# A change to a kernel

A Trainium2 kernel in Tile. Each change is traced through the code before it is run; then its result is given, and at the end why.

## The inputs

From the reference program:

~~~python
kernel_name = 'mk_conv_attn_hybrid_d4_conv_nchw96_3f3673'
~~~

The reference program's inputs, by name, type and shape:

~~~text
x: float32 [4, 96, 64, 64]
L0_conv_Win: float32 [192, 96]
L0_conv_conv_w: float32 [192, 1, 3, 3]
L0_conv_conv_b: float32 [192]
L0_conv_sel_w: float32 [4, 38, 192]
L0_conv_dt_w: float32 [4, 192, 6]
L0_conv_dt_b: float32 [4, 192]
L0_conv_A_logs: float32 [768, 16]
L0_conv_Ds: float32 [768]
L0_conv_ln_g: float32 [192]
L0_conv_ln_b: float32 [192]
L0_conv_Wout: float32 [96, 192]
L1_conv_w1: float32 [576, 96]
L1_conv_g1: float32 [576]
L1_conv_b1: float32 [576]
L1_conv_m1: float32 [576]
L1_conv_v1: float32 [576]
L1_conv_wd: float32 [576, 1, 3, 3]
L1_conv_gd: float32 [576]
L1_conv_bd: float32 [576]
L1_conv_md: float32 [576]
L1_conv_vd: float32 [576]
L1_conv_w2: float32 [96, 576]
L1_conv_g2: float32 [96]
L1_conv_b2: float32 [96]
L1_conv_m2: float32 [96]
L1_conv_v2: float32 [96]
L2_attn_w1: float32 [192, 96]
L2_attn_bn1_gamma: float32 [192]
L2_attn_bn1_beta: float32 [192]
L2_attn_bn1_mean: float32 [192]
L2_attn_bn1_var: float32 [192]
L2_attn_r: float32 [192, 192]
L2_attn_i: float32 [192, 192]
L2_attn_rb: float32 [192]
L2_attn_ib: float32 [192]
L2_attn_w2: float32 [96, 192]
L2_attn_bn2_gamma: float32 [96]
L2_attn_bn2_beta: float32 [96]
L2_attn_bn2_mean: float32 [96]
L2_attn_bn2_var: float32 [96]
L2_ffn_W1: float32 [384, 96]
L2_ffn_b1: float32 [384]
L2_ffn_W2: float32 [96, 384]
L2_ffn_b2: float32 [96]
L3_attn_Wqkv: float32 [96, 288]
L3_attn_bqkv: float32 [288]
L3_attn_Wff: float32 [96, 96]
L3_attn_bff: float32 [96]
L3_ffn_W1: float32 [384, 96]
L3_ffn_b1: float32 [384]
L3_ffn_W2: float32 [96, 384]
L3_ffn_b2: float32 [96]
~~~

## The kernel

This version passes the check below. Parts that the changes do not touch are left out, as marked.

~~~python
from contextlib import ExitStack
import numpy as np
import concourse.bass as bass
import concourse.tile as tile
from concourse import mybir
from concourse._compat import with_exitstack
F32 = mybir.dt.float32
F16 = mybir.dt.float16
F8 = mybir.dt.float8e5
AF = mybir.ActivationFunctionType
ALU = mybir.AluOpType
AX = mybir.AxisListType
PSUM = bass.MemoryType.PSUM
B, C, H, W = 4, 96, 64, 64
L = H * W
K, NS, R, DI = 4, 16, 6, 192
NE = R + 2 * NS
HID, NT1 = 576, 5
FF = 4 * C
CH = 512
NCH = L // CH
RPC = CH // W
NTOK = L // 128
NI, NJ = DI // 32, NS // 4
NE1 = NE + 1
POOL_C = (2, 5, 9, 12, 16, 19, 23)
ROWS1 = [128, 128, 128, 128, 64]
PE_CONV = (0, 1)
COLS = [
    ("convb_a", 1), ("convb_b", 1), ("ds_a", 4), ("ds_b", 4),
    ("lng_a", 1), ("lng_b", 1), ("lnb_a", 1), ("lnb_b", 1), ("alog", 96),
    ("g1", 5), ("b1", 5), ("m1", 5), ("v1", 5), ("gd", 5), ("bd", 5), ("md", 5), ("vd", 5),
    ("wd", 45), ("g2", 1), ("b2", 1), ("m2", 1), ("v2", 1),
    ("bn2_g", 1), ("bn2_b", 1), ("bn2_m", 1), ("bn2_v", 1),
    ("f2_b1", 3), ("f2_b2", 1), ("f3_b1", 3), ("f3_b2", 1), ("bff", 1),
]
ROWS = [
    ("convw", 9 * DI), ("g2", C), ("v2", C),
# ... lines 39 to 46 stand in the diff
        out[name] = slice(at, at + n)
        at += n
    return out, at
COL, NCOL = _offsets(COLS)
ROW, NROW = _offsets(ROWS)
CA, NCA = _offsets(CST_A)
CB, NCB = _offsets(CST_B)
@with_exitstack
def hybrid_kernel(ctx: ExitStack, tc: tile.TileContext, a: dict):
    nc = tc.nc
    mm = nc.tensor.matmul
    act = nc.scalar.activation
    x_mid = tc.dram_tile([B, C, L], F32, name="x_mid")
    small = ctx.enter_context(tc.tile_pool(name="small", bufs=1))
    cols = small.tile([128, NCOL], F32, name="cols")
    nc.sync.dma_start(cols, a["cols"])
    def col(name, i=0, rows=slice(0, 128)):
        at = COL[name].start + i
        return cols[rows, at : at + 1]
    def load_row(pool, name, parts, out=None):
        t = pool.tile([parts, ROW[name].stop - ROW[name].start], F32, name=f"row_{name}") if out is None else out
        nc.sync.dma_start(t, a["rows"][:, ROW[name]].partition_broadcast(parts))
        return t
    def rsqrt(out, var, eps):
# ... lines 71 to 76 stand in the diff
        rsqrt(s, v, eps)
        nc.vector.tensor_mul(s, s, g)
        nc.vector.tensor_mul(t, m, s)
        nc.vector.tensor_sub(t, b, t)
        return s, t
    with tc.tile_pool(name="ca", bufs=1) as ca, tc.tile_pool(name="xa", bufs=1) as xa, tc.tile_pool(
        name="psa", bufs=2, space=PSUM
    ) as psa, tc.tile_pool(name="dr", bufs=3, space=bass.MemoryType.DRAM) as dr:
        def bank(tag, bufs=None):
            return psa.tile([128, CH], F32, name=f"ps_{tag}", tag=tag, bufs=bufs)
# ... lines 87 to 111 stand in the diff
        ds_a = ca.tile([128, 1], F32, name="ds_a")
        ds_b = ca.tile([64, 1], F32, name="ds_b")
        nc.vector.reduce_sum(ds_a, cols[:, COL["ds_a"]], axis=AX.X)
        nc.vector.reduce_sum(ds_b, cols[:64, COL["ds_b"]], axis=AX.X)
        wo_a = ca.tile([128, C], F32, name="wo_a")
# ... lines 117 to 126 stand in the diff
        nc.vector.tensor_copy(wout_bias, p[:C, 0:1])
        nc.vector.tensor_scalar(wo_a, wo_a, col("lng_a"), None, ALU.mult)
        nc.vector.tensor_scalar(wo_b, wo_b, col("lng_b", rows=slice(0, 64)), None, ALU.mult)
# ... lines 130 to 137 stand in the diff
        with tc.tile_pool(name="prep_a", bufs=1) as pp:
            g2r, v2r = load_row(pp, "g2", 128), load_row(pp, "v2", 128)
            rsqrt(v2r, v2r, 1e-5)
            nc.vector.tensor_mul(v2r, v2r, g2r)
            nc.vector.tensor_mul(w2, w2, v2r.unsqueeze(1).to_broadcast([128, NT1, C]))
        def group_norm(xt, xp, wk):
            st = wk.tile([C, NCH, nc.vector.BN_STATS_DIM], F32, name="gn_st")
            for c in range(NCH):
                nc.vector.bn_stats(st[:, c, :], xt[:, c * CH : (c + 1) * CH])
            mv = wk.tile([C, 2], F32, name="gn_mv")
            nc.vector.bn_aggr(mv, st.rearrange("p c s -> p (c s)"))
            grp = cst[:C, CA["grp"]]
            gm = wk.tile([C, 4], F32, name="gn_g")
            p = bank("mm")
            mm(p[:C, 0:1], lhsT=grp, rhs=mv[:, 0:1], start=True, stop=True)
            nc.vector.tensor_copy(gm[:, 0:1], p[:C, 0:1])
            nc.vector.tensor_sub(gm[:, 1:2], mv[:, 0:1], gm[:, 0:1])
            nc.vector.scalar_tensor_tensor(gm[:, 1:2], gm[:, 1:2], gm[:, 1:2], mv[:, 1:2], ALU.mult, ALU.add)
            p = bank("mm")
# ... lines 157 to 165 stand in the diff
            nc.gpsimd.memset(t[:, 0, :], 0.0)
            nc.gpsimd.memset(t[:, H + 1, :], 0.0)
            nc.gpsimd.memset(t[:, 1 : H + 1, 0:1], 0.0)
            nc.gpsimd.memset(t[:, 1 : H + 1, W + 1 : W + 2], 0.0)
# ... lines 170 to 194 stand in the diff
                        scan_chunks(ua, ub, ya, yb, wk)
                    scan_output(xt, ya, yb, wk)
        def split(t):
            return t.rearrange("p (a b) -> p a b", a=RPC)
        def view(t, k, c):
            if k % 2 == 0:
                return split(t[:, c * CH : (c + 1) * CH])
            return t.rearrange("p (h w) -> p w h", h=H)[:, c * RPC : (c + 1) * RPC, :]
        def scan_chunks(ua, ub, ya, yb, wk):
            steps = [(k, n, NCH - 1 - n if k >= 2 else n) for k in range(K) for n in range(NCH)]
            def prepare(at):
                k, _, c = steps[at]
                p = bank("mm")
                mm(p[:NE], lhsT=sel_a[:, k, :], rhs=view(ua, k, c), start=True, stop=False)
                mm(p[:NE], lhsT=sel_b[:, k, :], rhs=view(ub, k, c), start=False, stop=True)
                xd = xds[at % 2]
                nc.scalar.copy(xd[:NE], p[:NE])
                bc = dr.tile([2 * NS, CH], F32, name="dram_bc")
                nc.sync.dma_start(bc, xd[: 2 * NS])
                delta = dr.tile([DI, CH], F32, name="dram_delta")
                du = dr.tile([DI, CH], F32, name="dram_du")
# ... lines 216 to 222 stand in the diff
                    act(z, z, AF.Ln, bias=1.0)
# ... lines 224 to 230 stand in the diff
            def load_states(s, j):
                for name, at in (("B", 4 * j), ("C", NS + 4 * j)):
                    t = wk.tile([128, CH], F32, name=f"rep_{name}", bufs=5)
                    nc.sync.dma_start(t, s["bc"][at : at + 4].unsqueeze(0).to_broadcast([32, 4, CH]))
                    s[name][j] = t
            def load_channels(s, i):
                for name, of in (("d", "delta"), ("g", "du")):
                    t = wk.tile([128, CH], F32, name=f"rep_{name}", bufs=9)
                    src = s[of][32 * i : 32 * i + 32].unsqueeze(1).to_broadcast([32, 4, CH])
                    nc.sync.dma_start(t, src)
                    s[name][i] = t
            def first_loads(s):
                load_states(s, 0)
# ... lines 244 to 252 left out
            for at, (k, n, c) in enumerate(steps):
                nxt = None
                if at + 1 < len(steps):
                    nxt = prepare(at + 1)
                    first_loads(nxt)
                order = slice(None, None, -1) if k >= 2 else slice(None)
                end = 0 if k >= 2 else CH - 1
                after = wk.tile([128, NI * NJ], F32, name="state") if n < NCH - 1 else None
                y01, y2 = bank("y01", 1), bank("y2", 1)
                for j in range(NJ):
                    for i in range(NI):
# ... lines 264 to 266 left out
                        da = bank("da")
                        act(da, cur["d"][i], AF.Exp, scale=aneg[:, av : av + 1])
                        db = wk.tile([128, CH], F32, name="db", bufs=3)
                        nc.gpsimd.tensor_mul(db, cur["g"][i], cur["B"][j])
                        h = wk.tile([128, CH], F32, name="hs") if pool_c else bank("h")
                        nc.vector.tensor_tensor_scan(
                            h[:, order], da[:, order], db[:, order],
                            0.0 if n == 0 else before[:, t : t + 1], ALU.mult, ALU.add,
                        )
                        if after is not None:
                            nc.scalar.copy(after[:, t : t + 1], h[:, end : end + 1])
                        hc = wk.tile([128, CH], F32, name="hc", bufs=3)
                        (nc.gpsimd if pool_c else nc.vector).tensor_mul(hc, h, cur["C"][j])
                        y = y01 if i < 4 else y2
                        q = 32 * (i % 4)
                        mm(y[q : q + 32], lhsT=cst[:, CA["stack"]], rhs=hc, start=j == 0, stop=j == NJ - 1)
                        if nxt is not None and j == NJ - 1 and i < NI // 2:
                            load_channels(nxt, NI // 2 + i)
                    if nxt is not None and j < NJ - 1:
# ... lines 286 to 295 stand in the diff
                for out, lo, hi in ((pa, 0, 128), (pb[:64], 128, DI)):
# ... lines 297 to 328 stand in the diff
                for t in PE_CONV:
                    diag[t] = hp.tile([128, 9, 128], F32, name=f"diag{t}")
                    wd = cols[:, COL["wd"].start + 9 * t : COL["wd"].start + 9 * t + 9]
                    nc.vector.tensor_mul(
                        diag[t], ident.unsqueeze(1).to_broadcast([128, 9, 128]),
                        wd.unsqueeze(2).to_broadcast([128, 9, 128]),
                    )
                h1 = []
                for t, rows in enumerate(ROWS1):
                    h = hp.tile([rows, H + 2, W + 2], F32, name=f"h1_{t}")
                    border(h)
                    h1.append(h)
                for c in range(NCH):
                    for t, rows in enumerate(ROWS1):
                        p = bank("da")
                        mm(p[:rows], lhsT=w1[:, t * 128 : t * 128 + rows], rhs=xt[:, c * CH : (c + 1) * CH],
                           start=True, stop=True)
                        act(h1[t][:, 1 + c * RPC : 1 + (c + 1) * RPC, 1 : W + 1],
                            p[:rows].rearrange("p (a b) -> p a b", a=RPC), AF.Relu,
                            bias=t1[:rows, t : t + 1], scale=s1[:rows, t : t + 1])
                for c in range(NCH):
                    h2 = []
                    for t, rows in enumerate(ROWS1):
                        def tap(i):
                            dy, dx = divmod(i, 3)
                            return h1[t][:, c * RPC + dy : c * RPC + dy + RPC, dx : dx + W]
                        if t in PE_CONV:
                            src = bank("h")
                            for i in range(9):
                                mm(src, lhsT=diag[t][:, i, :], rhs=tap(i), start=i == 0, stop=i == 8)
                        else:
                            src = wk.tile([rows, CH], F32, name="acc")
                            acc = src.rearrange("p (a b) -> p a b", a=RPC)
                            nc.vector.tensor_scalar(acc, tap(0), col("wd", 9 * t, slice(0, rows)), None, ALU.mult)
                            for i in range(1, 9):
                                nc.vector.scalar_tensor_tensor(
                                    acc, tap(i), col("wd", 9 * t + i, slice(0, rows)), acc, ALU.mult, ALU.add
                                )
                        h = wk.tile([rows, CH], F32, name=f"h2_{t}", bufs=2)
                        act(h, src[:rows], AF.Relu, bias=td[:rows, t : t + 1], scale=sd[:rows, t : t + 1])
                        h2.append(h)
                    po = bank("mm")
                    for t, rows in enumerate(ROWS1):
# ... lines 372 to 400 stand in the diff
        with tc.tile_pool(name="prep", bufs=1) as pp:
            w1t = pp.tile([C, DI], F32, name="w1t")
            nc.sync.dma_start(w1t, a["wa1_t"])
# ... lines 404 to 425 stand in the diff
                nc.sync.dma_start(w2f, a[f"{n}_w2_t"])
                nc.vector.tensor_copy(wq1, w1f, saturate=False)
                nc.vector.tensor_copy(wq2, w2f, saturate=False)
                at = COL[f"{n}_b1"].start
# ... lines 430 to 466 stand in the diff
            (nc.vector.tensor_copy if turn[0] else nc.scalar.copy)(out, src)
        def spectral(xt):
            layer_norm(xt, xn)
            for hh in range(2):
                hs = slice(hh * C, (hh + 1) * C)
                d = big.tile([128, C, 64], F32, name="d", tag="big")
                tok = xn.rearrange("p (a b) -> p b a", b=64)
                for g in range(16):
                    p = bank()
                    for e in range(4):
                        for s in (0, 64):
                            mm(p[s : s + 64, e * C : (e + 1) * C], lhsT=tok[:, g * 4 + e, :], rhs=wa1[:, hs],
                               start=True, stop=True)
                    nc.vector.scalar_tensor_tensor(
                        d[:, :, g * 4 : g * 4 + 4].rearrange("p h n -> p n h"),
# ... lines 482 to 487 stand in the diff
                    for e in range(8):
                        for s in (0, 64):
                            mm(p[s : s + 64, e * 64 : (e + 1) * 64], lhsT=d[:, g * 8 + e, :], rhs=r1[:, s : s + 64],
                               start=True, stop=True)
                    evacuate(z[:, :, g * 8 : g * 8 + 8].rearrange("p k h -> p h k"),
                             p.rearrange("p (h k) -> p h k", h=8))
                f = big.tile([128, C, 64], F32, name="f", tag="big")
                for g in range(16):
# ... lines 496 to 503 stand in the diff
                for g in range(C // 8):
                    p = bank()
                    for e in range(8):
                        for s in (0, 64):
                            mm(p[s : s + 64, e * 64 : (e + 1) * 64], lhsT=f[:, g * 8 + e, :], rhs=r2[:, s : s + 64],
# ... lines 509 to 521 stand in the diff
                    cs = slice(c * CH, (c + 1) * CH)
# ... lines 523 to 533 stand in the diff
                kv = wk.tile([128, 2 * C], F32, name="kv", bufs=3)
                evacuate(kv, p[:, : 2 * C])
                mm(pg[:C, :C], lhsT=kv[:, C : 2 * C], rhs=kv[:, :C], start=t == 0, stop=t == NTOK - 1)
            vk = wk.tile([C, C], F32, name="vk")
            nc.vector.tensor_mul(vk, pg[:C, :C], cst[:C, CB["mask"]])
            p = bank()
            mm(p[:C, :C], lhsT=vk, rhs=wff, start=True, stop=True)
            m1 = wk.tile([C, C], F32, name="m1")
# ... lines 542 to 559 stand in the diff
                hq = wk.tile([128, 3, CH], F8, name="hq")
                for m in range(3):
                    p = bank()
                    mm(p, lhsT=wq1[:, m * 128 : (m + 1) * 128], rhs=xq[:, cs], start=True, stop=True)
                    acc = wk.tile([128, CH], F16, name="acc16", bufs=3)
                    nc.scalar.copy(acc, p)
                    nc.vector.tensor_scalar(acc, acc, bq[:, m : m + 1], 0.0, ALU.add, ALU.max)
                    nc.gpsimd.tensor_copy(hq[:, m, :], acc, saturate=False)
                p = bank()
                for m in range(3):
                    mm(p[:C], lhsT=wq2[:, m, :], rhs=hq[:, m, :], start=m == 0, stop=m == 2)
# ... lines 571 to 582 stand in the diff
            feed_forward(xt, ffn[1], a["out"][b])
def _constants():
    f = np.float32
    i64 = np.arange(64)
    def pack(fields, width, values):
        out = np.zeros((128, width), f)
        for name, v in values.items():
            s = fields[name]
            out[: v.shape[0], s] = v
        return out
    cen = np.eye(DI) - 1.0 / DI
    cst_a = pack(CA, NCA, {
# ... lines 595 to 612 stand in the diff
    etab = np.concatenate([np.concatenate([c, -s], 2), np.concatenate([s, c], 2)], 0)
    gtab = np.concatenate([c, -s], 0)
    return {"cst_a": cst_a, "cst_b": cst_b, "etab": etab.astype(f), "gtab": gtab.astype(f)}
def _layout(v):
    def column(x):
        x = np.asarray(x)
        x = x.reshape(x.shape[0], -1)
        return np.pad(x, ((0, 128 - x.shape[0]), (0, 0)))
    def tiles(x, n):
# ... lines 622 to 627 stand in the diff
    l3 = {k[8:]: np.asarray(x) for k, x in v.items() if k.startswith("L3_attn_")}
    ff = {"f2": {k[7:]: np.asarray(x) for k, x in v.items() if k.startswith("L2_ffn_")},
          "f3": {k[7:]: np.asarray(x) for k, x in v.items() if k.startswith("L3_ffn_")}}
    ds = l0["Ds"].reshape(K, DI).T
    cols = {
        "convb_a": l0["conv_b"][:128], "convb_b": l0["conv_b"][128:],
        "ds_a": ds[:128], "ds_b": ds[128:],
        "lng_a": l0["ln_g"][:128], "lng_b": l0["ln_g"][128:],
        "lnb_a": l0["ln_b"][:128], "lnb_b": l0["ln_b"][128:],
        "alog": l0["A_logs"].reshape(K, NI, 32, NJ, 4).transpose(2, 4, 0, 1, 3).reshape(128, 96),
        "wd": tiles(l1["wd"].reshape(HID, 9), NT1),
        "bn2_g": l2["bn2_gamma"], "bn2_b": l2["bn2_beta"], "bn2_m": l2["bn2_mean"], "bn2_v": l2["bn2_var"],
        "bff": l3["bff"],
    }
    for n in ("g1", "b1", "m1", "v1", "gd", "bd", "md", "vd"):
        cols[n] = tiles(l1[n], NT1)
    for n in ("g2", "b2", "m2", "v2"):
        cols[n] = l1[n]
    for n, w in ff.items():
        cols[f"{n}_b1"] = tiles(w["b1"], 3)
        cols[f"{n}_b2"] = w["b2"]
    rows = {
        "convw": l0["conv_w"].reshape(DI, 9).T, "g2": l1["g2"], "v2": l1["v2"],
        "bn1_g": l2["bn1_gamma"], "bn1_b": l2["bn1_beta"], "bn1_m": l2["bn1_mean"], "bn1_v": l2["bn1_var"],
        "bn2_g": l2["bn2_gamma"], "bn2_v": l2["bn2_var"],
        "rd": np.diagonal(l2["r"]), "id": np.diagonal(l2["i"]),
# ... lines 654 to 677 stand in the diff
def kernel(**inputs):
    import concourse.bacc as bacc
    from concourse.bass_utils import run_bass_kernel_spmd
    arrays = _layout(inputs)
    nc = bacc.Bacc("TRN2", target_bir_lowering=False, num_devices=1)
    a = {
        n: nc.dram_tensor(f"in_{n}", x.shape, mybir.dt.from_np(x.dtype), kind="ExternalInput").ap()
        for n, x in arrays.items()
    }
    a["out"] = nc.dram_tensor("out", (B, C, L), F32, kind="ExternalOutput").ap()
    with tile.TileContext(nc) as tc:
        hybrid_kernel(tc, a)
    r = run_bass_kernel_spmd(nc, [{f"in_{n}": x for n, x in arrays.items()}], core_ids=[0])
    return r.results[0]["out"].reshape(B, C, H, W)
~~~

## The check

Each version is built for the chip and then run in the instruction-level simulator with its race detector on. The run must end, and the outputs must be finite and agree with the reference within bounds. A version can fail by a data race, a semaphore race, a deadlock, NaN or inf, wrong values, a read of memory that it has not written, or a refusal by the build. The simulator fills memory that was never written with NaN and refuses most reads of bytes that still belong to an earlier tile. Tile gives a tile its slot at its first write; tiles of one tag take their slots in the order in which the code first writes them, while other ready work may be reordered; a deadlock over slots is found when the kernel is built.

## Change 1, to the kernel above

~~~diff
--- before.py
+++ after.py
@@ -39,8 +39,8 @@
     ("bn1_g", DI), ("bn1_b", DI), ("bn1_m", DI), ("bn1_v", DI), ("bn2_g", C), ("bn2_v", C),
     ("rd", DI), ("id", DI),
 ]
-CST_A = [("ident", 128), ("cen_a", DI), ("cen_b", DI), ("stack", 32), ("grp", C), ("ones", 1)]
-CST_B = [("ident", 128), ("cen", C), ("ones", 1), ("r1", 128), ("r2", 128), ("mask", C), ("ri", 128)]
+CST_A = [("ident", 128), ("cen_a", DI), ("cen_b", DI), ("stack", 32), ("grp", C), ("mean_a", C), ("mean_b", C)]
+CST_B = [("cen", C), ("mean", C), ("r1", 128), ("r2", 128), ("mask", C)]
 def _offsets(fields):
     at, out = 0, {}
     for name, n in fields:
@@ -71,6 +71,9 @@
         nc.vector.tensor_scalar(out, var, eps, None, ALU.add)
         act(out, out, AF.Sqrt)
         nc.vector.reciprocal(out, out)
+    def rsqrt_wide(out, var, eps):
+        act(out, var, AF.Ln, bias=eps)
+        act(out, out, AF.Exp, scale=-0.5)
     def bn_fold(pool, g, b, m, v, eps, name):
         s = pool.tile(list(g.shape), F32, name=f"{name}_s")
         t = pool.tile(list(g.shape), F32, name=f"{name}_t")
@@ -87,25 +90,27 @@
         cst = ca.tile([128, NCA], F32, name="cst_a")
         nc.sync.dma_start(cst, a["cst_a"])
         ident = cst[:, CA["ident"]]
-        ones = cst[:, CA["ones"]]
-        win = ca.tile([C, DI], F32, name="win")
+        eps = ca.tile([128, 1], F32, name="eps_a")
+        nc.gpsimd.memset(eps, 1e-5)
+        win = ca.tile([128, DI], F32, name="win")
         nc.sync.dma_start(win, a["win_t"])
         sel_a = ca.tile([128, K, NE], F32, name="sel_a")
         nc.sync.dma_start(sel_a, a["sel_a"])
-        sel_b = ca.tile([64, K, NE], F32, name="sel_b")
+        sel_b = ca.tile([128, K, NE], F32, name="sel_b")
         nc.sync.dma_start(sel_b, a["sel_b"])
-        dtw = ca.tile([NE1, K, DI], F32, name="dtw")
-        nc.sync.dma_start(dtw[2 * NS : NE1], a["dtw_t"])
-        xds = [ca.tile([NE1, CH], F32, name=f"xd{i}") for i in range(2)]
+        dtw = ca.tile([128, K, DI], F32, name="dtw")
+        nc.sync.dma_start(dtw, a["dtw_t"])
+        xds = [ca.tile([128, CH], F32, name=f"xd{i}") for i in range(2)]
         for t in xds:
+            nc.gpsimd.memset(t, 0.0)
             nc.gpsimd.memset(t[2 * NS : NE1], 1.0)
-        w1 = ca.tile([C, HID], F32, name="w1")
+        w1 = ca.tile([128, HID], F32, name="w1")
         nc.sync.dma_start(w1, a["w1_t"])
         w2 = ca.tile([128, NT1, C], F32, name="w2")
         nc.sync.dma_start(w2, a["w2_t"])
-        taps = ca.tile([C, 9, DI], F32, name="taps")
-        load_row(ca, "convw", C, taps.rearrange("p t d -> p (t d)"))
-        nc.vector.tensor_mul(taps, taps, win.unsqueeze(1).to_broadcast([C, 9, DI]))
+        taps = ca.tile([128, 9, DI], F32, name="taps")
+        load_row(ca, "convw", 128, taps.rearrange("p t d -> p (t d)"))
+        nc.vector.tensor_mul(taps, taps, win.unsqueeze(1).to_broadcast([128, 9, DI]))
         aneg = ca.tile([128, 96], F32, name="aneg")
         act(aneg, cols[:, COL["alog"]], AF.Exp)
         nc.vector.tensor_scalar(aneg, aneg, -1.0, None, ALU.mult)
@@ -117,10 +122,12 @@
         wo_b = ca.tile([64, C], F32, name="wo_b")
         nc.sync.dma_start(wo_a, a["wout_t"][0:128])
         nc.sync.dma_start(wo_b, a["wout_t"][128:DI])
-        cen_a, cen_b = cst[:, CA["cen_a"]], cst[:64, CA["cen_b"]]
+        cen_a, cen_b = cst[:, CA["cen_a"]], cst[:, CA["cen_b"]]
+        mean_a, mean_b = cst[:, CA["mean_a"]], cst[:, CA["mean_b"]]
         wout_bias = ca.tile([C, 1], F32, name="wout_bias")
         wc_a = ca.tile([128, C], F32, name="wc_a")
-        wc_b = ca.tile([64, C], F32, name="wc_b")
+        wc_b = ca.tile([128, C], F32, name="wc_b")
+        nc.gpsimd.memset(wc_b, 0.0)
         p = bank("mm")
         mm(p[:C, 0:1], lhsT=wo_a, rhs=col("lnb_a"), start=True, stop=False)
         mm(p[:C, 0:1], lhsT=wo_b, rhs=col("lnb_b", rows=slice(0, 64)), start=False, stop=True)
@@ -130,8 +137,8 @@
         for wc, lo, hi in ((wc_a, 0, 128), (wc_b, 128, DI)):
             p = bank("mm")
             mm(p[: hi - lo, :C], lhsT=cen_a[:, lo:hi], rhs=wo_a, start=True, stop=False)
-            mm(p[: hi - lo, :C], lhsT=cen_b[:, lo:hi], rhs=wo_b, start=False, stop=True)
-            nc.vector.tensor_copy(wc, p[: hi - lo, :C])
+            mm(p[: hi - lo, :C], lhsT=cen_b[:64, lo:hi], rhs=wo_b, start=False, stop=True)
+            nc.vector.tensor_copy(wc[: hi - lo], p[: hi - lo, :C])
         s1, t1 = bn_fold(ca, *(cols[:, COL[n]] for n in ("g1", "b1", "m1", "v1")), 1e-5, "bn_1")
         sd, td = bn_fold(ca, *(cols[:, COL[n]] for n in ("gd", "bd", "md", "vd")), 1e-5, "bn_d")
         _, t2 = bn_fold(ca, *(cols[:C, COL[n]] for n in ("g2", "b2", "m2", "v2")), 1e-5, "bn_2")
@@ -157,9 +164,10 @@
             mm(p[:C, 0:1], lhsT=grp, rhs=gm[:, 1:2], start=True, stop=True)
             rsqrt(gm[:, 2:3], p[:C, 0:1], 1e-5)
             nc.vector.scalar_tensor_tensor(gm[:, 3:4], gm[:, 0:1], -1.0, gm[:, 2:3], ALU.mult, ALU.mult)
-            border(xp)
+            border(xp[:C])
+            nc.gpsimd.memset(xp[C:], 0.0)
             nc.vector.tensor_scalar(
-                xp[:, 1 : H + 1, 1 : W + 1], xt.rearrange("p (h w) -> p h w", h=H),
+                xp[:C, 1 : H + 1, 1 : W + 1], xt.rearrange("p (h w) -> p h w", h=H),
                 gm[:, 2:3], gm[:, 3:4], ALU.mult, ALU.add,
             )
         def border(t):
@@ -170,25 +178,34 @@
         def scan_block(xt):
             with tc.tile_pool(name="u", bufs=1) as up:
                 ua = up.tile([128, L], F32, name="ua")
-                ub = up.tile([64, L], F32, name="ub")
+                ub = up.tile([128, L], F32, name="ub")
+                nc.gpsimd.memset(ub[64:], 0.0)
                 with tc.tile_pool(name="gn", bufs=1) as gp:
-                    xp = gp.tile([C, H + 2, W + 2], F32, name="xp")
-                    group_norm(xt, xp, gp)
-                    for c in range(NCH):
-                        pa, pb = bank("mm"), bank("da")
+                    xp = gp.tile([128, H + 2, W + 2], F32, name="xp")
+                    group_norm(xt[:C], xp, gp)
+                    for c in range(0, NCH, 2):
+                        pa, pb = (bank("mm"), bank("mm")), bank("da")
                         for t in range(9):
                             dy, dx = divmod(t, 3)
-                            rhs = xp[:, c * RPC + dy : c * RPC + dy + RPC, dx : dx + W]
-                            mm(pa, lhsT=taps[:, t, 0:128], rhs=rhs, start=t == 0, stop=t == 8)
-                            mm(pb[:64], lhsT=taps[:, t, 128:DI], rhs=rhs, start=t == 0, stop=t == 8)
-                        cs = slice(c * CH, (c + 1) * CH)
-                        act(ua[:, cs], pa, AF.Silu, bias=col("convb_a"))
-                        last_silu = act(ub[:, cs], pb[:64], AF.Silu, bias=col("convb_b", rows=slice(0, 64)))
+                            rhs = [
+                                xp[:, e * RPC + dy : e * RPC + dy + RPC, dx : dx + W] for e in (c, c + 1)
+                            ]
+                            for e in (0, 1):
+                                mm(pa[e], lhsT=taps[:, t, 0:128], rhs=rhs[e], start=t == 0, stop=t == 8)
+                            for e in (0, 1):
+                                mm(pb[64 * e : 64 * e + 64], lhsT=taps[:, t, 128:DI], rhs=rhs[e],
+                                   start=t == 0, stop=t == 8)
+                        for e in (0, 1):
+                            cs = slice((c + e) * CH, (c + e + 1) * CH)
+                            act(ua[:, cs], pa[e], AF.Silu, bias=col("convb_a"))
+                            last_silu = act(ub[:64, cs], pb[64 * e : 64 * e + 64], AF.Silu,
+                                            bias=col("convb_b", rows=slice(0, 64)))
                 with tc.tile_pool(name="y", bufs=1) as yp, tc.tile_pool(name="wk", bufs=2) as wk:
                     ya = yp.tile([128, L], F32, name="ya")
-                    yb = yp.tile([64, L], F32, name="yb")
+                    yb = yp.tile([128, L], F32, name="yb")
+                    nc.gpsimd.memset(yb[64:], 0.0)
                     nc.vector.tensor_scalar(ya, ua, ds_a, None, ALU.mult)
-                    nc.vector.tensor_scalar(yb, ub, ds_b, None, ALU.mult)
+                    nc.vector.tensor_scalar(yb[:64], ub[:64], ds_b, None, ALU.mult)
                     with tc.issue_after(last_silu.ins):
                         tables = nc.scalar.preload_act_table_set("natural_log_exp_and_others")
                     with tc.issue_after(tables.ins):
@@ -216,7 +233,7 @@
                 for u, lo, hi in ((ua, 0, 128), (ub, 128, DI)):
                     m = hi - lo
                     p = bank("mm")
-                    mm(p[:m], lhsT=dtw[2 * NS : NE1, k, lo:hi], rhs=xd[2 * NS : NE1], start=True, stop=True)
+                    mm(p[:m], lhsT=dtw[:, k, lo:hi], rhs=xd, start=True, stop=True)
                     z = wk.tile([m, CH], F32, name=f"z{lo}", bufs=1)
                     act(z, p[:m], AF.Abs)
                     act(z, z, AF.Exp, scale=-1.0)
@@ -224,7 +241,7 @@
                     d = wk.tile([m, CH], F32, name=f"delta{lo}", bufs=1)
                     nc.vector.scalar_tensor_tensor(d, p[:m], 0.0, z, ALU.max, ALU.add)
                     g = wk.tile([m, CH], F32, name=f"du{lo}", bufs=1)
-                    nc.vector.tensor_mul(split(g), split(d), view(u, k, c))
+                    nc.vector.tensor_mul(split(g), split(d), view(u[:m], k, c))
                     nc.sync.dma_start(delta[lo:hi], d)
                     nc.sync.dma_start(du[lo:hi], g)
                 return {"bc": bc, "delta": delta, "du": du, "B": {}, "C": {}, "d": {}, "g": {}}
@@ -286,10 +303,9 @@
                         load_states(nxt, j + 1)
                 before = after
                 nc.vector.tensor_add(view(ya, k, c), view(ya, k, c), split(y01))
-                nc.vector.tensor_add(view(yb, k, c), view(yb, k, c), split(y2[0:64]))
+                nc.vector.tensor_add(view(yb[:64], k, c), view(yb[:64], k, c), split(y2[0:64]))
                 cur = nxt
         def scan_output(xt, ya, yb, wk):
-            pv = bank("y2", 1)
             for c in range(NCH):
                 cs = slice(c * CH, (c + 1) * CH)
                 pa, pb = bank("mm"), bank("da")
@@ -297,32 +313,19 @@
                     mm(out, lhsT=cen_a[:, lo:hi], rhs=ya[:, cs], start=True, stop=False)
                     mm(out, lhsT=cen_b[:, lo:hi], rhs=yb[:, cs], start=False, stop=True)
                 qa = wk.tile([128, CH], F32, name="qa", tag="rep_d", bufs=9)
-                qb = wk.tile([64, CH], F32, name="qb", tag="rep_g", bufs=9)
+                qb = wk.tile([128, CH], F32, name="qb", tag="rep_g", bufs=9)
                 act(qa, pa, AF.Square)
-                act(qb, pb[:64], AF.Square)
-                for t in range(CH // 128):
-                    at = c * (CH // 128) + t
-                    ts = slice(t * 128, (t + 1) * 128)
-                    mm(pv[:, at : at + 1], lhsT=qa[:, ts], rhs=ones, start=True, stop=False)
-                    mm(pv[:, at : at + 1], lhsT=qb[:, ts], rhs=ones[:64], start=False, stop=True)
-            r = wk.tile([128, NTOK], F32, name="ln_r")
-            rsqrt(r, pv[:, :NTOK], 1e-5)
-            for c in range(NCH):
-                cs = slice(c * CH, (c + 1) * CH)
-                pr = bank("da")
-                spread(pr, r, c, C)
-                rb = wk.tile([C, CH], F32, name="rb", tag="db", bufs=3)
-                nc.scalar.copy(rb, pr[:C])
-                po = bank("mm")
+                act(qb[:64], pb[:64], AF.Square)
+                v = bank("h")
+                mm(v[:C], lhsT=mean_a, rhs=qa, start=True, stop=False)
+                mm(v[:C], lhsT=mean_b[:64], rhs=qb[:64], start=False, stop=True)
+                r = wk.tile([C, CH], F32, name="rb", tag="db", bufs=3)
+                rsqrt_wide(r, v[:C], eps[:C])
+                po = bank("y01", 1)
                 mm(po[:C], lhsT=wc_a, rhs=ya[:, cs], start=True, stop=False)
                 mm(po[:C], lhsT=wc_b, rhs=yb[:, cs], start=False, stop=True)
-                nc.vector.tensor_mul(rb, rb, po[:C])
-                nc.vector.scalar_tensor_tensor(xt[:, cs], rb, wout_bias, xt[:, cs], ALU.add, ALU.add)
-        def spread(out, r, c, m):
-            for t in range(CH // 128):
-                at = c * (CH // 128) + t
-                mm(out[:m, t * 128 : (t + 1) * 128], lhsT=r[:, at : at + 1].to_broadcast([128, m]),
-                   rhs=ident, start=True, stop=True)
+                nc.vector.tensor_mul(r, r, po[:C])
+                nc.vector.scalar_tensor_tensor(xt[:C, cs], r, wout_bias, xt[:C, cs], ALU.add, ALU.add)
         def conv_block(b, xt):
             with tc.tile_pool(name="h1", bufs=1) as hp, tc.tile_pool(name="wk1", bufs=3) as wk:
                 diag = {}
@@ -372,29 +375,34 @@
                         mm(po[:C], lhsT=w2[:rows, t, :], rhs=h2[t], start=t == 0, stop=t == NT1 - 1)
                     o = wk.tile([C, CH], F32, name="o1")
                     cs = slice(c * CH, (c + 1) * CH)
-                    nc.vector.scalar_tensor_tensor(o, po[:C], t2, xt[:, cs], ALU.add, ALU.add)
+                    nc.vector.scalar_tensor_tensor(o, po[:C], t2, xt[:C, cs], ALU.add, ALU.add)
                     nc.sync.dma_start(x_mid[b, :, cs], o)
+        xt = xa.tile([128, L], F32, name="xt")
+        nc.gpsimd.memset(xt[C:], 0.0)
         for b in range(B):
-            xt = xa.tile([C, L], F32, name="xt")
-            nc.sync.dma_start(xt, a["x"][b])
+            nc.sync.dma_start(xt[:C], a["x"][b])
             scan_block(xt)
             conv_block(b, xt)
-    with tc.tile_pool(name="cb", bufs=1) as cb, tc.tile_pool(name="xb", bufs=2) as xb, tc.tile_pool(
+    with tc.tile_pool(name="cb", bufs=1) as cb, tc.tile_pool(name="xb", bufs=1) as xb, tc.tile_pool(
         name="xn", bufs=1
     ) as xnp, tc.tile_pool(name="big", bufs=2) as big, tc.tile_pool(name="wkb", bufs=2) as wk, tc.tile_pool(
-        name="psb", bufs=6, space=PSUM
+        name="psb", bufs=4, space=PSUM
     ) as psb:
         def bank(tag="mm", bufs=None):
             return psb.tile([128, CH], F32, name=f"psb_{tag}", tag=tag, bufs=bufs)
         cst = cb.tile([128, NCB], F32, name="cst_b")
         nc.sync.dma_start(cst, a["cst_b"])
-        ident, r1, r2 = cst[:, CB["ident"]], cst[:, CB["r1"]], cst[:, CB["r2"]]
-        cen, ones = cst[:C, CB["cen"]], cst[:C, CB["ones"]]
+        r1, r2 = cst[:, CB["r1"]], cst[:, CB["r2"]]
+        cen, mean = cst[:, CB["cen"]], cst[:, CB["mean"]]
+        eps = cb.tile([128, 1], F32, name="eps_b")
+        nc.gpsimd.memset(eps, 1e-5)
+        nc.scalar.preload_act_table_set("natural_log_exp_and_others")
         etab = cb.tile([128, 64, 128], F32, name="etab")
         gtab = cb.tile([128, 64, 64], F32, name="gtab")
         nc.sync.dma_start(etab, a["etab"])
         nc.sync.dma_start(gtab, a["gtab"])
-        wa1 = cb.tile([C + 1, DI], F32, name="wa1")
+        wa1 = cb.tile([128, DI], F32, name="wa1")
+        nc.gpsimd.memset(wa1, 0.0)
         rdid = cb.tile([128, DI], F32, name="rdid")
         load_row(cb, "rd", 64, rdid[0:64])
         load_row(cb, "id", 64, rdid[64:128])
@@ -404,22 +412,24 @@
             s, t = bn_fold(pp, *(load_row(pp, n, C + 1) for n in ("bn1_g", "bn1_b", "bn1_m", "bn1_v")), 1e-5, "bna")
             nc.vector.tensor_mul(wa1[0:C], w1t, s[0:C])
             nc.vector.tensor_copy(wa1[C : C + 1], t[C : C + 1])
-            wa2 = cb.tile([C, 2, C], F32, name="wa2")
+            wa2 = cb.tile([128, 2, C], F32, name="wa2")
             nc.sync.dma_start(wa2, a["wa2_t"])
-            g, v = load_row(pp, "bn2_g", C), load_row(pp, "bn2_v", C)
+            g, v = load_row(pp, "bn2_g", 128), load_row(pp, "bn2_v", 128)
             rsqrt(v, v, 1e-5)
             nc.vector.tensor_mul(v, v, g)
-            nc.vector.tensor_mul(wa2, wa2, v.unsqueeze(1).to_broadcast([C, 2, C]))
+            nc.vector.tensor_mul(wa2, wa2, v.unsqueeze(1).to_broadcast([128, 2, C]))
         _, ta2 = bn_fold(cb, *(cols[:C, COL[n]] for n in ("bn2_g", "bn2_b", "bn2_m", "bn2_v")), 1e-5, "bnb")
-        rib = cb.tile([2, 2, DI], F32, name="rib")
-        nc.sync.dma_start(rib, a["rib"])
+        rib = cb.tile([128, DI], F32, name="rib")
+        for at in (0, 1):
+            nc.sync.dma_start(rib[64 * at : 64 * at + 1], a["rib"][at : at + 1])
+            nc.vector.tensor_scalar(rib[64 * at : 64 * at + 1], rib[64 * at : 64 * at + 1], 64.0, None, ALU.mult)
         ffn = []
         for n in ("f2", "f3"):
-            wq1 = cb.tile([C, FF], F8, name=f"{n}_w1q")
+            wq1 = cb.tile([128, FF], F8, name=f"{n}_w1q")
             wq2 = cb.tile([128, 3, C], F8, name=f"{n}_w2q")
             bq = cb.tile([128, 4], F32, name=f"{n}_bq")
             with tc.tile_pool(name=f"prep_{n}", bufs=1) as pp:
-                w1f = pp.tile([C, FF], F32, name="w1f")
+                w1f = pp.tile([128, FF], F32, name="w1f")
                 w2f = pp.tile([128, 3, C], F32, name="w2f")
                 b8 = pp.tile([128, 4], F8, name="b8")
                 nc.sync.dma_start(w1f, a[f"{n}_w1_t"])
@@ -430,37 +440,36 @@
                 nc.vector.tensor_copy(b8, cols[:, at : at + 4], saturate=False)
                 nc.vector.tensor_copy(bq, b8)
             ffn.append((wq1, wq2, bq))
-        wkv = cb.tile([C + 1, 2 * C], F32, name="wkv")
+        wkv = cb.tile([128, 2 * C], F32, name="wkv")
         nc.sync.dma_start(wkv, a["wkv"])
         wq = cb.tile([C, C + 1], F32, name="wq")
         nc.sync.dma_start(wq, a["wq_t"])
         wff = cb.tile([C, C], F32, name="wff")
         nc.sync.dma_start(wff, a["wff"])
-        xn = xnp.tile([C + 1, L], F32, name="xn")
+        xn = xnp.tile([128, L], F32, name="xn")
+        nc.gpsimd.memset(xn[C:], 0.0)
         nc.gpsimd.memset(xn[C : C + 1], 1.0)
+        xq = xnp.tile([128, L], F8, name="xq")
+        nc.gpsimd.memset(xq[C:], 0.0)
+        xts = [xb.tile([128, L], F32, name=f"xt{i}") for i in range(2)]
+        sqs = [xnp.tile([128, CH], F32, name=f"sq{i}") for i in range(2)]
+        for t in (*xts, *sqs):
+            nc.gpsimd.memset(t[C:], 0.0)
         def layer_norm(xt, out):
-            pv = bank("acc", 2)
             for c in range(NCH):
                 cs = slice(c * CH, (c + 1) * CH)
-                p = bank()
+                p = bank("cen", 3)
                 mm(p[:C], lhsT=cen, rhs=xt[:, cs], start=True, stop=True)
-                q = wk.tile([C, CH], F32, name="sq")
-                act(q, p[:C], AF.Square)
-                nc.vector.tensor_copy(xn[:C, cs], p[:C])
-                for t in range(CH // 128):
-                    at = c * (CH // 128) + t
-                    mm(pv[:, at : at + 1], lhsT=q[:, t * 128 : (t + 1) * 128], rhs=ones, start=True, stop=True)
-            r = wk.tile([128, NTOK], F32, name="ln_r")
-            rsqrt(r, pv[:, :NTOK], 1e-5)
-            for c in range(NCH):
-                cs = slice(c * CH, (c + 1) * CH)
-                p = bank()
-                for t in range(CH // 128):
-                    at = c * (CH // 128) + t
-                    mm(p[:C, t * 128 : (t + 1) * 128], lhsT=r[:, at : at + 1].to_broadcast([128, C]),
-                       rhs=ident, start=True, stop=True)
-                nc.vector.tensor_tensor(out[:C, cs], xn[:C, cs], p[:C], ALU.mult,
+                q = sqs[c % 2]
+                act(q[:C], p[:C], AF.Square)
+                v = bank()
+                mm(v[:C], lhsT=mean, rhs=q, start=True, stop=True)
+                r = wk.tile([C, CH], F32, name="ln_r")
+                rsqrt_wide(r, v[:C], eps[:C])
+                nc.vector.tensor_tensor(out[:C, cs], r, p[:C], ALU.mult,
                                         **({"saturate": False} if out.dtype == F8 else {}))
+        ys = big.tile([128, 64, 64], F32, name="y", tag="y", bufs=1)
+        nc.gpsimd.memset(ys[C:], 0.0)
         turn = [0]
         def evacuate(out, src):
             turn[0] ^= 1
@@ -482,6 +491,10 @@
                         p[:, : 4 * C].rearrange("p (n h) -> p n h", n=4), 0.0,
                         rdid[:, hs].unsqueeze(1).to_broadcast([128, 4, C]), ALU.max, ALU.mult,
                     )
+                    if g == 0:
+                        for at in (0, 64):
+                            first = d[at : at + 1, :, 0]
+                            nc.vector.tensor_add(first, first, rib[at : at + 1, hs])
                 z = big.tile([128, 64, C], F32, name="z", tag="big")
                 for g in range(C // 8):
                     p = bank()
@@ -496,8 +509,7 @@
                     p = bank()
                     for e in range(4):
                         o = p[:, e * C : (e + 1) * C]
-                        mm(o, lhsT=cst[:2, CB["ri"]], rhs=rib[:, 0, hs], start=True, stop=False)
-                        mm(o, lhsT=etab[:, g * 4 + e, :], rhs=z[:, g * 4 + e, :], start=False, stop=True)
+                        mm(o, lhsT=etab[:, g * 4 + e, :], rhs=z[:, g * 4 + e, :], start=True, stop=True)
                     act(f[:, :, g * 4 : g * 4 + 4].rearrange("p h k -> p k h"),
                         p[:, : 4 * C].rearrange("p (k h) -> p k h", k=4), AF.Relu)
                 v = big.tile([128, 64, C], F32, name="v", tag="big")
@@ -509,13 +521,13 @@
                                start=True, stop=True)
                     evacuate(v[:, :, g * 8 : g * 8 + 8].rearrange("p n h -> p h n"),
                              p.rearrange("p (h n) -> p h n", h=8))
-                y = big.tile([C, 64, 64], F32, name="y", tag="y", bufs=1)
+                y = ys
                 for g in range(8):
                     p = bank()
                     for e in range(8):
                         mm(p[:C, e * 64 : (e + 1) * 64], lhsT=v[:, g * 8 + e, :], rhs=gtab[:, g * 8 + e, :],
                            start=True, stop=True)
-                    evacuate(y[:, :, g * 8 : g * 8 + 8].rearrange("p a b -> p b a"),
+                    evacuate(y[:C, :, g * 8 : g * 8 + 8].rearrange("p a b -> p b a"),
                              p[:C].rearrange("p (b a) -> p b a", b=8))
                 yf = y.rearrange("p a b -> p (a b)")
                 for c in range(NCH):
@@ -523,11 +535,13 @@
                     p = bank()
                     mm(p[:C], lhsT=wa2[:, hh, :], rhs=yf[:, cs], start=True, stop=True)
                     nc.vector.scalar_tensor_tensor(
-                        xt[:, cs], p[:C], ta2 if hh == 0 else 0.0, xt[:, cs], ALU.add, ALU.add
+                        xt[:C, cs], p[:C], ta2 if hh == 0 else 0.0, xt[:C, cs], ALU.add, ALU.add
                     )
+        m2s = cb.tile([128, C], F32, name="m2")
+        nc.gpsimd.memset(m2s, 0.0)
         def attention(xt):
             layer_norm(xt, xn)
-            pg = bank("acc", 2)
+            pg = bank("acc", 1)
             for t in range(NTOK):
                 p = bank()
                 mm(p[:, : 2 * C], lhsT=xn[:, t * 128 : (t + 1) * 128], rhs=wkv, start=True, stop=True)
@@ -542,18 +556,17 @@
             nc.vector.tensor_copy(m1, p[:C, :C])
             p = bank()
             mm(p[: C + 1, :C], lhsT=wq, rhs=m1, start=True, stop=True)
-            m2 = wk.tile([C + 1, C], F32, name="m2")
-            nc.vector.tensor_copy(m2, p[: C + 1, :C])
+            m2 = m2s
+            nc.vector.tensor_copy(m2[: C + 1], p[: C + 1, :C])
             for c in range(NCH):
                 cs = slice(c * CH, (c + 1) * CH)
                 p = bank()
                 mm(p[:C], lhsT=m2, rhs=xn[:, cs], start=True, stop=True)
                 nc.vector.scalar_tensor_tensor(
-                    xt[:, cs], p[:C], col("bff", rows=slice(0, C)), xt[:, cs], ALU.add, ALU.add
+                    xt[:C, cs], p[:C], col("bff", rows=slice(0, C)), xt[:C, cs], ALU.add, ALU.add
                 )
         def feed_forward(xt, weights, out=None):
             wq1, wq2, bq = weights
-            xq = wk.tile([C, L], F8, name="xq", bufs=1)
             layer_norm(xt, xq)
             for c in range(NCH):
                 cs = slice(c * CH, (c + 1) * CH)
@@ -571,12 +584,12 @@
                 acc = wk.tile([C, CH], F16, name="out16")
                 nc.scalar.copy(acc, p[:C])
                 nc.vector.tensor_scalar(acc, acc, bq[:C, 3:4], None, ALU.add)
-                nc.vector.tensor_add(xt[:, cs], xt[:, cs], acc)
+                nc.vector.tensor_add(xt[:C, cs], xt[:C, cs], acc)
                 if out is not None:
-                    nc.sync.dma_start(out[:, cs], xt[:, cs])
+                    nc.sync.dma_start(out[:, cs], xt[:C, cs])
         for b in range(B):
-            xt = xb.tile([C, L], F32, name="xt")
-            nc.sync.dma_start(xt, x_mid[b])
+            xt = xts[b % 2]
+            nc.sync.dma_start(xt[:C], x_mid[b])
             spectral(xt)
             feed_forward(xt, ffn[0])
             attention(xt)
@@ -595,18 +608,15 @@
         "ident": np.eye(128), "cen_a": cen[:128], "cen_b": cen[128:],
         "stack": np.repeat(np.eye(32), 4, 0),
         "grp": np.kron(np.eye(32), np.full((3, 3), 1.0 / 3.0)),
-        "ones": np.full((128, 1), 1.0 / DI),
+        "mean_a": np.full((128, C), 1.0 / DI), "mean_b": np.full((64, C), 1.0 / DI),
     })
     th = 2 * np.pi * np.outer(i64, i64) / 64
     c, s = np.cos(th), np.sin(th)
     r1 = np.block([[c, -s], [s, c]])
     r2 = np.block([[c, s], [-s, c]])
-    ri = np.zeros((2, 128))
-    ri[0, :64] = 1.0
-    ri[1, 64:] = 1.0
     cst_b = pack(CB, NCB, {
-        "ident": np.eye(128), "cen": np.eye(C) - 1.0 / C, "ones": np.full((C, 1), 1.0 / C),
-        "r1": r1, "r2": r2, "mask": np.kron(np.eye(6), np.full((16, 16), 0.25)), "ri": ri,
+        "cen": np.eye(C) - 1.0 / C, "mean": np.full((C, C), 1.0 / C),
+        "r1": r1, "r2": r2, "mask": np.kron(np.eye(6), np.full((16, 16), 0.25)),
     })
     phi = 2 * np.pi * (i64[:, None, None] * i64[None, :, None] / 4096 + i64[:, None, None] * i64[None, None, :] / 64)
     c, s = np.cos(phi) / 64, np.sin(phi) / 64
@@ -622,6 +632,8 @@
         x = np.asarray(x)
         x = np.pad(x, [(0, n * 128 - x.shape[0])] + [(0, 0)] * (x.ndim - 1))
         return np.moveaxis(x.reshape(n, 128, *x.shape[1:]), 0, 1)
+    def rows128(x, first=0):
+        return np.pad(x, [(first, 128 - first - x.shape[0])] + [(0, 0)] * (x.ndim - 1))
     l0 = {k[8:]: np.asarray(x) for k, x in v.items() if k.startswith("L0_conv_")}
     l1 = {k[8:]: np.asarray(x) for k, x in v.items() if k.startswith("L1_conv_")}
     l2 = {k[8:]: np.asarray(x) for k, x in v.items() if k.startswith("L2_attn_")}
@@ -654,24 +666,23 @@
     }
     selw = np.roll(l0["sel_w"], -R, 1).transpose(2, 0, 1)
     wqkv, bqkv = l3["Wqkv"], l3["bqkv"]
-    rib = np.stack([l2["rb"], l2["ib"]])
     out = {
         "x": np.asarray(v["x"]).reshape(B, C, L),
         "cols": np.concatenate([column(cols[n]) for n, _ in COLS], 1),
         "rows": np.concatenate([np.asarray(rows[n]).reshape(1, -1) for n, _ in ROWS], 1),
-        "win_t": l0["Win"].T,
-        "sel_a": selw[:128], "sel_b": selw[128:],
-        "dtw_t": np.concatenate([l0["dt_w"].transpose(2, 0, 1), l0["dt_b"][None]], 0),
+        "win_t": rows128(l0["Win"].T),
+        "sel_a": selw[:128], "sel_b": rows128(selw[128:]),
+        "dtw_t": rows128(np.concatenate([l0["dt_w"].transpose(2, 0, 1), l0["dt_b"][None]], 0), 2 * NS),
         "wout_t": l0["Wout"].T,
-        "w1_t": l1["w1"].T, "w2_t": tiles(l1["w2"].T, NT1),
-        "wa1_t": l2["w1"].T, "wa2_t": l2["w2"].T.reshape(2, C, C).transpose(1, 0, 2),
-        "rib": np.stack([rib, rib], 1),
-        "wkv": np.concatenate([wqkv[:, C:], bqkv[None, C:]], 0),
+        "w1_t": rows128(l1["w1"].T), "w2_t": tiles(l1["w2"].T, NT1),
+        "wa1_t": l2["w1"].T, "wa2_t": rows128(l2["w2"].T.reshape(2, C, C).transpose(1, 0, 2)),
+        "rib": np.stack([l2["rb"], l2["ib"]]),
+        "wkv": rows128(np.concatenate([wqkv[:, C:], bqkv[None, C:]], 0)),
         "wq_t": np.concatenate([wqkv[:, :C], bqkv[None, :C]], 0).T,
         "wff": l3["Wff"],
     }
     for n, w in ff.items():
-        out[f"{n}_w1_t"] = w["W1"].T
+        out[f"{n}_w1_t"] = rows128(w["W1"].T)
         out[f"{n}_w2_t"] = tiles(w["W2"].T, 3)
     out.update(_constants())
     return {k: np.ascontiguousarray(x) for k, x in out.items()}
~~~

### Trace

1. The diff in order:
 - `CST_A`/`CST_B`: `ones`, `ri` and B's `ident` go; `mean_a`, `mean_b`, `mean` come.
 - `rsqrt_wide` is added: Ln with bias, then Exp with scale -0.5.
 - Phase A constants: `win`, `sel_b`, `dtw`, `xds`, `w1`, `taps`, `wc_b`, `cen_b` become 128 rows; `eps` is new.
 - `group_norm`: `xp` has 128 rows, with rows 96.. zeroed.
 - `scan_block`: two chunks per trip, `pa` in two `mm` banks, `pb` in halves of one `da` bank; `ub`, `yb` have 128 rows.
 - `prepare`, `scan_chunks`: sliced views and a full-height `dtw` matmul.
 - `scan_output`: one pass over tags `mm`, `da`, `h`, `y01`, `db`; `pv` and `spread` go.
 - `xt` is allocated once in phase A.
 - Phase B: PSUM tags `mm` 4, `cen` 3, `acc` 1; persistent `xts`, `sqs`, `xq`, `ys`, `m2s`; padded weights.
 - `rib` moves from the frequency domain into `d`.
 - Host arrays are padded by `rows128`.

2. PSUM count. Phase A: `mm` 2 + `da` 2 + `h` 2 + `y01` 1 + `y2` 1 = 8. Phase B: 4 + 3 + 1 = 8. Each is exactly the eight banks.

3. Phase A convolution, trip c=0: `pa` takes both `mm` slots and `pb` one `da` slot. For t=0 the matmuls write `pa[0]`, `pa[1]`, `pb[0:64]`, `pb[64:128]`, all with start. Does the second start in `pb` clear the first group's bits? The Trainium skill's PSUM page makes the zero region the bank times the 32-partition quadrants written. Rows 0-63 are quadrants 0-1 and rows 64-127 are quadrants 2-3, so the groups are independent. At c=2 `pa[0]` needs the old slot released; its only reader is the Silu, already written in program order. At c=6, e=7 the rows run from 56+dy to at most 66, within H+2=66. No cycle forms and every chunk 0..7 is covered.

4. `act(ub[:64, cs], pb[64 * e : 64 * e + 64], ...)` at e=1 reads PSUM partitions 64-127 and writes SBUF 0-63, bias on 0-63. Is that legal? All starts are multiples of 32. The different-quadrant restriction concerns two SBUF inputs of VectorE; here one input is PSUM and the engine is ScalarE. The Trainium skill states no ban for this form. It carries a small residual doubt, not a fault.

5. Padding rows in phase A. A NaN row times zero would still be NaN, so every row 0-127 needs a writer.
 - `xp[C:]` is zeroed for 96-127; `border(xp[:C])` plus the interior write cover 0-95.
 - `taps`: `load_row(ca, "convw", 128, ...)` fills all rows, and `win_t` is `rows128`, so rows 96.. are zero.
 - `ub[64:]` and `yb[64:]` are zeroed inside each `scan_block`, after their pools open.
 - `sel_b` is padded from 64 to 128 rows; `w1` from 96; `xt[C:]` is zeroed once and the per-batch DMA touches `xt[:C]` only.
 - `cen_b` rows 64.. come from `np.zeros` in `pack`; `wc_b` is memset, then rows 0-63 are copied.
 All covered.

6. `mm(p[:m], lhsT=dtw[:, k, lo:hi], rhs=xd)`: NE=38, so the copy writes `xd` rows 0-37; row 38 holds 1.0 from `t[2 * NS : NE1]`, and rows 39.. hold 0. `rows128(..., 2 * NS)` pads 32 rows before the 7 rows of dt weights and bias, giving rows 32-38, and 128-32-7=89 behind. The two memsets overlap, but Tile orders them by tile access. The product is the old one.

7. `scan_output`: `mean_a` [128,96] times `qa` plus `mean_b[:64]` times `qb[:64]` yields sum/192 on all 96 partitions, the variance. `qb[64:]` stays unwritten; is it read? The matmul takes `qb[:64]` only. `r = exp(-0.5*ln(v+1e-5))`; v is not negative, so Ln is finite, and `eps` was memset to 1e-5. `po` in the single `y01` slot is read by `tensor_mul` before the next chunk's first write, and no other `y01` tile is open. No slot cycle.

8. Phase B `layer_norm`, c=0,1,7: `p` takes one of the three `cen` slots, `q` uses `sqs[0]`,`sqs[1]`,`sqs[1]`. `sqs[..][C:]` is zeroed and rows 0-95 are written by Square. `cen`, `mean` rows 96.. are packed zero. `p` lives until the final multiply; three slots suffice. The final multiply has `r` in SBUF and `p` in PSUM, only one PSUM input as the skill requires. Aliasing: `out` is `xn` or `xq`, and the input is `xt`, so nothing overwrites its own source. The old centred copy in `xn` has no remaining reader.

9. Padding rows in phase B: `wa1` is memset whole, then rows 0-96 written; `xn[C:]` is 0, then row 96 is 1.0; `wkv` is `rows128` of 97 rows; `m2s` is zeroed, then `m2[: C + 1]` copied; `ys[C:]` zero with `wa2` padded and its scale loaded on 128 rows; `xq[C:]` zero with `w1f` padded; `xts[C:]` zero. `ys` and `m2s` are never reallocated, so their zero rows survive all batches, and reuse of the lower rows is tracked.

10. `rib`: the old code added `rb` to real rows and `ib` to imaginary rows of every frequency. The new code adds 64·`rb` at `d[0, :, 0]` and 64·`ib` at `d[64, :, 0]`. Is that a constant spectrum? `tok[:, b, :]` puts a on partitions and b in the last axis, so the touched point is a=0,b=0. In `r1`, row 0 is cos=1, sin=0 for each k; row 64 gives real s=0, imaginary c=1. In `etab`, b=0 makes phi 0, so c=1/64 and s=0. The result is 64·`rb`/64 in real rows and `ib` in imaginary rows. The add follows the relu and `rdid` product, so neither distorts it. `g == 0` wrote columns 0-3 earlier, and later g leave column 0 alone. Both operands start at partition 0, or both at 64, so the VectorE quadrant restriction is kept. Only rows 0 and 64 of `rib` are read, both loaded and scaled. The etab matmul now has start=True, stop=True. Correct.

11. Function tables: Sqrt from `bn_fold` runs after the new preload of the log/exp set in program order. The ScalarE page says a compiler pass puts a load before each activation needing one, so the preload cannot leave Sqrt on the wrong table; phase A already mixes preload and Sqrt across batches.

12. Phase B space in bytes: cb about 57,900, xb 32,768, xn pool 16,384+4,096+4,096=24,576, big 49,152+16,384=65,536, wk about 16,100, `cols` 848; about 197,700. The temporary `prep` pool adds about 6,000, some 204,000 against about 212,800. Phase A grows by under 1 KiB and sums to about 195,000. Both fit.

13. Removed names: `ident` remains for the phase A diagonals; the phase B lines that used `ident`, `ones` and `ri` are replaced. `last_silu` is still bound to the last Silu for `issue_after`. The fp8 input `xq` may round differently near ties because of Exp/Ln error; that error is far below an fp8 step and few elements flip.

14. Weighing: no certain fault appears. The riskiest new access is the pair of interleaved groups in `pb`, closed by `pb[64 * e : 64 * e + 64]` lying in separate quadrants; next is the ScalarE read from partition 64. The `rib` rewrite holds algebraically. The forecast is a pass.

Verdict before the run: it passes the check (chance of passing: 88 in 100).

### Result

The version passed the check. It also gave the right result on a Trainium2 chip.

## Why change 1 passed

A near version read memory that it had not written, or went out of bounds:

~~~text
RuntimeError: Attempt to read data for sbuf tensor xt_44902 (id: 11001) accessed memory that's potentially conflicting with
  - xt_44890 (line 455, id: 10995)
~~~

From that version to this one:

~~~diff
--- before.py
+++ after.py
@@ -384,5 +384,5 @@
             scan_block(xt)
             conv_block(b, xt)
-    with tc.tile_pool(name="cb", bufs=1) as cb, tc.tile_pool(name="xb", bufs=2) as xb, tc.tile_pool(
+    with tc.tile_pool(name="cb", bufs=1) as cb, tc.tile_pool(name="xb", bufs=1) as xb, tc.tile_pool(
         name="xn", bufs=1
     ) as xnp, tc.tile_pool(name="big", bufs=2) as big, tc.tile_pool(name="wkb", bufs=2) as wk, tc.tile_pool(
@@ -452,8 +452,7 @@
         xq = xnp.tile([128, L], F8, name="xq")
         nc.gpsimd.memset(xq[C:], 0.0)
-        for _ in range(2):
-            t = xb.tile([128, L], F32, name="xt")
-            nc.gpsimd.memset(t[C:], 0.0)
-            t = wk.tile([128, CH], F32, name="sq")
+        xts = [xb.tile([128, L], F32, name=f"xt{i}") for i in range(2)]
+        sqs = [xnp.tile([128, CH], F32, name=f"sq{i}") for i in range(2)]
+        for t in (*xts, *sqs):
             nc.gpsimd.memset(t[C:], 0.0)
         def layer_norm(xt, out):
@@ -462,5 +461,5 @@
                 p = bank("cen", 3)
                 mm(p[:C], lhsT=cen, rhs=xt[:, cs], start=True, stop=True)
-                q = wk.tile([128, CH], F32, name="sq")
+                q = sqs[c % 2]
                 act(q[:C], p[:C], AF.Square)
                 v = bank()
@@ -590,5 +589,5 @@
                     nc.sync.dma_start(out[:, cs], xt[:C, cs])
         for b in range(B):
-            xt = xb.tile([128, L], F32, name="xt")
+            xt = xts[b % 2]
             nc.sync.dma_start(xt[:C], x_mid[b])
             spectral(xt)
~~~

The easiest place to break was the full-height contraction. `mm(p[:C], lhsT=cen, rhs=xt[:, cs], ...)` reads 128 rows, while `nc.sync.dma_start(xt[:C], x_mid[b])` writes only 96. Zero rows in `cen` do not help if the moving rows are NaN or belong to another tile.

The passing version allocates `xts` and `sqs` once, clears `t[C:]` for each, and picks `xts[b % 2]` and `sqs[c % 2]`. The zeros then belong to the same tile that is read, in every batch and chunk. `ys`, `m2s`, `xn` and `xq` follow the same pattern.

The near version cleared rows of tiles made in a setup loop, then called `xb.tile(...)` again for each batch. The message says a read of `xt_44902` touches memory still tied to `xt_44890`. The reader is likely the `cen` matmul, since it is the first full-height read of `xt`; the message does not name the instruction. The deciding rule comes from the check and the message: bytes written under an earlier tile do not count as written for a later tile in its slot. The `sq` tiles had the same fault in the near version (not run that far). Whether the near version would go wrong on a chip is not run.

The trace in hindsight. The forecast was right. Steps 5, 6, 8 and 9 decided it: they found a writer for every padding row, and step 1 had listed `xts`, `sqs`, `ys` and `m2s` as persistent. Step 9 said "never reallocated" only of `ys` and `m2s`; for `xts` it gave just the zeroing, though the near version turned on exactly that. The recount of step 12 gives the same 197,700 bytes or so, and `wk` is 16,128. The result and the chip run settle step 4's doubt about the ScalarE read from partition 64 into partition 0, the two groups in `pb` of step 3, and the `rib` algebra of step 10. Step 11 rests partly on a compiler pass placing table loads.

To carry over. When a matmul is widened to 128 rows and the padding is zeroed only once, check that every later read uses that same tile object, because a new `tile()` call on the slot does not inherit the zeros in this check.
